# A change to a kernel

A Trainium2 kernel in Tile. Each change is traced through the code before it is run; then its result is given, and at the end why.

## The inputs

The reference program's inputs, by name, type and shape:

~~~text
x: float32 [625, 512]
src: int32 [20625]
dst: int32 [20625]
edge_type_4: int32 [20625]
edge_weight: float32 [20625]
L0_gnn_W_self: float32 [512, 512]
L0_gnn_b_self: float32 [512]
L0_gnn_W_rel: float32 [4, 512, 512]
L0_gnn_b_rel: float32 [4, 512]
L0_gnn_ln1_g: float32 [512]
L0_gnn_ln1_b: float32 [512]
L0_gnn_ln2_g: float32 [512]
L0_gnn_ln2_b: float32 [512]
L0_gnn_W_ffn1: float32 [512, 1024]
L0_gnn_b_ffn1: float32 [1024]
L0_gnn_W_ffn2: float32 [1024, 512]
L0_gnn_b_ffn2: float32 [512]
~~~

## The kernel

This version passes the check below. Parts that the changes do not touch are left out, as marked.

~~~python
from contextlib import ExitStack
import math
import concourse.bass as bass
import concourse.tile as tile
from concourse import mybir
from concourse.masks import make_identity
from concourse._compat import with_exitstack
F32 = mybir.dt.float32
F32R = mybir.dt.float32r
I32 = mybir.dt.int32
BF16 = mybir.dt.bfloat16
AF = mybir.ActivationFunctionType
ALU = mybir.AluOpType
P = 128
EG = 3
# ... lines 16 to 22 stand in the diff
        def edge_of(node, sign):
            q = min(node, n_nodes) / n_nodes
            return node * per_node + sign * (4.0 * math.sqrt(n_free * q * (1.0 - q)) + 1.0)
        self.window = []
        for j in range(n_tiles):
            lo = max((n for n in range(n_nodes) if edge_of(n, 1) <= j * P), default=0)
            hi = min((n for n in range(n_nodes) if edge_of(n, -1) > j * P + P - 1), default=n_nodes)
            self.window.append((lo, hi))
        self.gap = nb * P - n_nodes
        self.gap_at = 2 * P - 1
        self.first = [b * P - (self.gap if b > 1 else 0) for b in range(nb)]
        self.rows = [(self.gap - 1 if b == 2 else 0, P - (b == 1)) for b in range(nb)]
        inner = [j for j in range(n_tiles) if set(self.blocks_of(j)) <= set(range(1, nb - 1))]
        self.group0, self.groups = inner[0], len(inner) // EG
        for j in range(self.group0, self.group0 + EG * self.groups, EG):
            self.window[j:j + EG] = [(self.window[j][0], self.window[j + EG - 1][1])] * EG
        self.s1, self.s8 = round(P / per_node), round(8 * P / per_node)
        starts = [self.s8 * (j // 8) + self.s1 * (j % 8) for j in range(n_tiles)]
        self.base = min(w[0] - s for w, s in zip(self.window, starts))
        self.width = max(w[1] - s for w, s in zip(self.window, starts)) - self.base
        self.starts = [s + self.base for s in starts]
        self.blocks = [self.blocks_of(j) for j in range(n_tiles)]
        self.window = [(self.row(lo), self.row(hi - 1) + 1) for lo, hi in self.window]
    def blocks_of(self, j):
        lo, hi = self.window[j]
        return list(range(self.row(lo) // P, self.row(hi - 1) // P + 1))
    def row(self, node):
        return node + (self.gap if node >= self.gap_at else 0)
    def lines(self):
        outer = [(b, [j for j, bs in enumerate(self.blocks) if bs == [b]]) for b in (0, len(self.first) - 1)]
        return [(b, t[0], min(len(t), most)) for (b, t), most in zip(outer, LINES)]
ORDER = []
class Plan:
# ... lines 56 to 61 left out
    def op(self, engine, us, fn, after=(), take=(), give=(), lag=0.08, rank=None, order=False, level=None):
# ... lines 63 to 67 left out
        o.after = [(a, a.us if order and a.engine == engine else a.us + (0.0 if a.engine == engine == "PE" else a.lag))
                   for a in after if a is not None]
        o.n, o.at, o.nexts, o.buffers = len(self.ops), None, [], {}
        for a, _ in o.after:
# ... lines 72 to 82 left out
    def written(self):
        unused, done = {k: list(n) for k, n in self.tiles.items()}, set()
        for n in ORDER:
            o = self.ops[n]
            assert all(a in done for a, _ in o.after)
# ... lines 88 to 90 left out
            for k, of, at in ((*g, 0)[:3] for g in o.give if not isinstance(g, str)):
                unused[k].append(of.buffers[k][at] if isinstance(of, Plan.Op) else of)
# ... lines 93 to 95 left out
    def times(self):
        left, order, t = list(self.ops), [], 0.0
        free, buffers, back = {"POOL": 3.9, "DVE": 1.2}, dict(self.buffers), []
# ... lines 99 to 101 left out
        while left:
# ... lines 103 to 115 left out
            for o in can.values():
# ... lines 117 to 123 left out
                for k in o.give:
                    k, of, at = (k, None, 0) if isinstance(k, str) else (*k, 0)[:3]
                    back.append((t + o.us + o.lag, k, of.buffers[k][at] if isinstance(of, Plan.Op) else of))
# ... lines 127 to 129 left out
            if not can:
                times = [e[0] for e in back] + list(free.values())
                times += [max(a.at + d for a, d in o.after) for o in left
                          if o.after and all(a.at is not None for a, _ in o.after)]
# ... lines 134 to 136 left out
def gnn_layer(ctx, tc, x, edges, edge_line, edge_groups, w_self, w_rel, w_ffn1, w_ffn2, rows_in, bf_in, out, n_edges):
    nc = tc.nc
    N, D = out.shape
    R = w_rel.shape[0]
    F = w_ffn1.shape[2]
    NT = edges.shape[2]
    NB = -(-N // P)
    NP = NB * P
# ... lines 145 to 147 left out
    ep = EdgePlan(N, NT, n_edges - N, NB)
    plan = ep.blocks
    NC = R * NB
    HOTS = 8
    OUTER = (0, NB - 1)
    tiles_of = {b: [j for j in range(NT) if plan[j] == [b]] for b in OUTER}
# ... lines 154 to 157 left out
    const = ctx.enter_context(tc.tile_pool(name="const", bufs=1))
    work = ctx.enter_context(tc.tile_pool(name="work", bufs=2))
    dram = ctx.enter_context(tc.tile_pool(name="dram", bufs=1, space=bass.MemoryType.DRAM))
    ps = ctx.enter_context(tc.tile_pool(name="ps", bufs=1, space=bass.MemoryType.PSUM))
    ps_acc = ctx.enter_context(tc.tile_pool(name="ps_acc", bufs=1, space=bass.MemoryType.PSUM))
    ps_one = ctx.enter_context(tc.tile_pool(name="ps_one", bufs=1, space=bass.MemoryType.PSUM))
    ps_add = ctx.enter_context(tc.tile_pool(name="ps_add", bufs=1, space=bass.MemoryType.PSUM))
    mid = ctx.enter_context(tc.tile_pool(name="mid", bufs=1))
# ... lines 166 to 169 left out
        n = given.get(kind, 0)
        if laid_out and laid_out[0].now is not None and kind in laid_out[0].now:
            n = next(laid_out[0].now[kind])
        else:
            given[kind] = (n + 1) % len(own_buffers[kind])
        return own_buffers[kind][n]
    early_stack = ctx.enter_context(ExitStack())
    early = early_stack.enter_context(tc.tile_pool(name="early", bufs=1))
    xs = const.tile([P, NB, D], F32, name="xs")
    brel_bc = early.tile([P, R * D], F32, name="brel_bc")
    rows = const.tile([P, 5 * D], F32, name="rows")
    bf2_bc = early.tile([P, D], F32, name="bf2_bc")
    ed = const.tile([P, 4, NT], I32, name="ed")
    ws_sb = const.tile([P, KD, D], F32, name="ws_sb")
    bf = const.tile([P, KF + KD], F32, name="bf")
    bf1 = bf[:, :KF]
    w1_sb = const.tile([P, KD, F], F32, name="w1_sb")
    w2_sb = const.tile([P, KF, D], F32, name="w2_sb")
    def load_x(b0, b1):
        nc.sync.dma_start(xs[:, b0:b1, :], x[ep.first[b0]:ep.first[b0] + (b1 - b0) * P, :].rearrange("(b p) d -> p b d", p=P))
    def load_wr(r, ks=((0, KD),)):
        wr_sb.setdefault(r, None)
        if wr_sb[r] is None:
            wr_sb[r] = early.tile([P, KD, D], F32, tag="wr", name=f"wr_{r}", bufs=2)
        for k0, k1 in ks:
            nc.sync.dma_start(wr_sb[r][:, k0:k1, :],
                              w_rel[r, :, k0:k1, :])
    wr_sb = {}
    zeros = const.tile([P, D], BF16, name="zeros")
    nc.vector.memset(zeros, 0.0)
    lines = ep.lines()
    line, cells = [], []
# ... lines 202 to 212 stand in the diff
    def load_rows(to, n0, n1):
        nc.sync.dma_start(to, bass.AP(tensor=rows_in.tensor, offset=rows_in.offset + n0,
                                      ap=[[0, P], [1, n1 - n0]]))
    nc.scalar.dma_start(xs[:, 0, D // 2:], x[:P, D // 2:])
    nc.sync.dma_start(xs[:, 0, :D // 2], x[:P, :D // 2])
    load_wr(0, [(0, 1)])
# ... lines 219 to 230 stand in the diff
    load_rows(brel_bc[:, D:], D, R * D)
    load_rows(rows, R * D, (R + 5) * D)
    load_rows(bf2_bc, (R + 5) * D, (R + 6) * D)
    def later_loads(r):
        if r == 0:
            load_wr(2)
            clear_cells(1)
            nc.sync.dma_start(ws_sb, w_self)
            nc.sync.dma_start(bf, bf_in)
        if r == 1:
            load_wr(3)
            nc.sync.dma_start(w1_sb, w_ffn1)
        if r == 2:
            nc.sync.dma_start(w2_sb, w_ffn2)
    bself_bc, g1_bc, b1_bc, g2_bc, b2_bc = (
        rows[:, i * D:(i + 1) * D] for i in range(5))
    ident = const.tile([P, P], F32, name="ident")
    make_identity(nc, ident)
    ones = const.tile([P, 1], F32, name="ones")
    nc.vector.memset(ones, 1.0)
    gelu_of = const.tile([P, 1], F32, name="gelu_of")
    GROUP0, GROUPS = ep.group0, ep.groups
    INNER = NB - len(OUTER)
    xw = const.tile([P, 5, INNER], F32, name="xw")
    x_cols = const.tile([P, INNER, EG, 3], F32, name="x_cols")
    x_on = const.tile([P, INNER, EG - 1], F32, name="x_on")
    x_step = const.tile([P, INNER, EG], F32, name="x_step")
    x_row = const.tile([P, INNER], I32, name="x_row")
    x_one = const.tile([P, 4, INNER], F32, name="x_one")
    x_hots = const.tile([P, INNER, P], F32R, name="x_hots")
    x_group = const.tile([P, INNER], I32, name="x_group")
    x_edges = const.tile([P, INNER, EG, 4], I32, name="x_edges")
# ... lines 263 to 268 left out
    before = early.tile([P, P], F32, name="before")
    all_ones = early.tile([P, P], F32, name="all_ones")
    half = const.tile([P, 1], F32, name="half")
    nc.vector.memset(half, -0.5)
    node_row = const.tile([P, NP], F32, name="node_row")
    nc.gpsimd.iota(node_row, pattern=[[1, NP]], base=0, channel_multiplier=0,
# ... lines 275 to 291 left out
    def rsqrt_pow(t):
        v, y = t[:, 0:1], t[:, 1:2]
        nc.gpsimd.tensor_tensor(y, v, half, op=ALU.pow)
        return y
# ... lines 296 to 300 left out
    def transposed(dest, in_, name):
        n = dest.shape[1]
        nc.scalar.copy(dest, turn(in_, name, n)[:, :n, :])
    z = const.tile([P, NB, D], F32, name="z")
    own_buffers["T"] = [const.tile([P, KD, P + 1], F32, name=f"T_{b}") for b in range(NB)]
    hT = [t[:, :, :P] for t in own_buffers["T"]]
    rx = const.tile([P, NB, 3], F32, name="rx")
    def pre_norm(i, mean):
        for c in (slice(0, D // 2), slice(D // 2, D)) if i == 0 else (slice(0, D),):
            nc.vector.tensor_scalar(z[:, i, c], xs[:, i, c], mean, 0.0, op0=ALU.subtract, op1=ALU.max)
        nc.vector.tensor_scalar(rx[:, i, 0:1], var_of[i], EPS, None, op0=ALU.add)
        rsqrt_pow(rx[:, i, :])
    junk = ps_acc.tile([P, D], F32, tag="acc", name="junk")
    def centre_x(i):
        nc.scalar.activation(junk, xs[:, i, :], AF.Copy, accum_out=rx[:, i, 0:1])
        nc.scalar.activation(rx[:, i, 2:3], rx[:, i, 0:1], AF.Copy, scale=-1.0 / D)
        nc.scalar.activation(z[:, i, :], xs[:, i, :], AF.Relu, bias=rx[:, i, 2:3])
    def spread_x(i):
        nc.scalar.activation(junk, xs[:, i, :], AF.Square, bias=rx[:, i, 2:3], accum_out=rx[:, i, 0:1])
        nc.scalar.activation(rx[:, i, 0:1], rx[:, i, 0:1], AF.Copy, scale=1.0 / D, bias=EPS)
    var_of = {}
    def x_stats(i):
        st = work.tile([P, 2 if i == 0 else 1, 6], F32, tag="bn", name=f"st_x{i}", bufs=HOTS)
        w = D // st.shape[1]
        for h in range(st.shape[1]):
# ... lines 326 to 338 left out
    def table_rows(r, i, between=None):
        c = r * NB + i
        cuts = (0, 3 * D // 4, D) if c == NC - 1 else (0, D)
        at = [slice(*h) for h in zip(cuts, cuts[1:])]
        p = [buffer("ps") for h in at]
        for p_, h in zip(p, at):
# ... lines 345 to 359 left out
        for p_, h in zip(p, at):
            made_row.append(nc.vector.scalar_tensor_tensor(m[:, h], p_[:, :h.stop - h.start], rx[:, i, 1:2],
                                           brel_bc[:, r * D + h.start:r * D + h.stop], op0=ALU.mult, op1=ALU.add).ins)
            stored.append(nc.sync.dma_start(table[row0:row0 + P, h], m[:, h]).ins)
    begun = set()
    def accumulate(b, rows_, of, scale):
        halves = [h for h in range(rows_.start // (P // 2), rows_.stop // (P // 2))]
        of_kind = [[h for h in halves if ((b, h) in begun) == k] for k in (False, True)]
        for k, hs in enumerate(of_kind):
            if hs:
                at = slice(hs[0] * (P // 2), (hs[-1] + 1) * (P // 2))
                nc.vector.scalar_tensor_tensor(z[at, b, :], of[at, :], scale[at, :], z[at, b, :] if k else bself_bc[at, :],
                                               op0=ALU.mult, op1=ALU.add)
                begun.update((b, h) for h in hs)
    def self_part(i):
        p = []
        def half_of(k0):
            if k0 == 0:
                p.append(buffer("ps"))
            for k in range(k0, k0 + KD // 2):
                nc.tensor.matmul(p[0], hT[i][:, k, :], ws_sb[:, k, :],
                                 start=(k == 0), stop=(k == KD - 1))
        def added():
            accumulate(i, slice(0, P), p[0], rx[:, i, 1:2])
        return (lambda: half_of(0)), (lambda: half_of(KD // 2)), added
    fl = const.tile([P, 3, NT], F32, name="fl")
    src_f, dst_f, typ_f = fl[:, 0, :], fl[:, 1, :], fl[:, 2, :]
    wgt = ed[:, 3, :].bitcast(F32)
    row_i = const.tile([P, NT], I32, name="row_i")
    node_i = early.tile([P, 2, NT], I32, name="node_i")
    shift = early.tile([P, 2, NT], F32, name="shift")
    n_out = const.tile([1, 1], I32, name="n_out")
    lim = early.tile([P, 4, NT], F32, name="lim")
    limits = []
# ... lines 394 to 405 stand in the diff
        nc.vector.tensor_tensor(lim[:, 0, :], dst_f, lim[:, 0, :], op=ALU.is_lt)
        nc.vector.tensor_tensor(lim[:, 1, :], dst_f, lim[:, 1, :], op=ALU.is_ge)
        nc.vector.tensor_scalar(lim[:, 3, :], lim[:, 2, :], float(ep.width), None, op0=ALU.is_ge)
        nc.vector.tensor_scalar(lim[:, 2, :], lim[:, 2, :], 0.0, None, op0=ALU.is_lt)
        cnt = const.tile([P, 1], F32, name="cnt")
        nc.vector.reduce_sum(cnt, lim.rearrange("p a t -> p (a t)"), axis=mybir.AxisListType.X)
        def total():
            pcnt = buffer("ps")
            nc.tensor.matmul(pcnt[0:1, 0:1], cnt, ones, start=True, stop=False)
            nc.tensor.matmul(pcnt[0:1, 0:1], x_missing, ones, start=False, stop=False)
            for i in range(2 * len(lines)):
                nc.tensor.matmul(pcnt[0:1, 0:1], far[:, i:i + 1], ones, start=False, stop=(i == 2 * len(lines) - 1))
            return lambda: nc.vector.tensor_copy(n_out, pcnt[0:1, 0:1])
        return total
    banked_blocks = [(b, j0 + m, n - m) for (b, j0, n), (_, _, m) in zip(outer, lines) if n > m]
    NE = sum(n for _, _, n in banked_blocks)
    GW = D // NC
    scattered_to = max(window(lines[1][0], lines[1][1] + k)[1] for k in range(lines[1][2]))
    outer_tiles = [(b, j) for b, j0, n in banked_blocks for j in range(j0, j0 + n)]
    bank_of = []
    for b, j in outer_tiles:
        lo, hi = window(b, j)
        if not bank_of or bank_of[-1][0] != b or hi - bank_of[-1][1] > GW:
            bank_of.append([b, lo, hi])
        else:
            bank_of.append(bank_of[-1])
            bank_of[-1][2] = hi
    key = mid.tile([P, 3, NE], F32, name="key")
    sums_w = {}
    key_row = node_row[:, :GW * NC]
    w2 = mid.tile([P, 2, NE], F32R, name="w2")
    def outer_columns():
        ki = key[:, 0:2, :].bitcast(I32)
        nc.vector.tensor_copy(fl, ed[:, 0:3, :])
        nc.vector.tensor_scalar(shift, fl[:, 0:2, :], float(ep.gap_at), float(ep.gap), op0=ALU.is_ge, op1=ALU.mult)
# ... lines 441 to 443 left out
        for b, j0, n in banked_blocks:
            to, at = slice(k, k + n), slice(j0, j0 + n)
            nc.vector.tensor_scalar(ki[:, 0, to], node_i[:, 0, at], P - 1, None, op0=ALU.bitwise_and)
            nc.vector.tensor_scalar(ki[:, 1, to], node_i[:, 0, at], 7, None, op0=ALU.logical_shift_right)
            nc.vector.tensor_scalar(key[:, 2, to], lim[:, 0, at], float(b * P), None, op0=ALU.max)
# ... lines 449 to 454 left out
        for _, j0, n in banked_blocks:
            to, at = slice(k, k + n), slice(j0, j0 + n)
            nc.vector.scalar_tensor_tensor(key[:, 1, to], typ_f[:, at], float(NB), key[:, 1, to],
                                           op0=ALU.mult, op1=ALU.add)
            k += n
        nc.vector.scalar_tensor_tensor(key[:, 1, :], key[:, 2, :], float(NC), key[:, 1, :],
                                       op0=ALU.mult, op1=ALU.add)
    bank = {}
    def empty_bank(k):
        b, n0, n1 = bank_of[k]
        p, t = bank[b, n0], mid.tile([P, D], F32, tag="sum", name=f"sum_{b}_{n0}", bufs=SUM)
# ... lines 466 to 491 left out
    def node_hots(k0, n, box):
        box["oh"] = buffer("os")
        nc.vector.tensor_tensor(box["oh"][:, :n, :], key[:, 0, k0:k0 + n].unsqueeze(2).to_broadcast([P, n, P]),
                                node_row[:, :P].unsqueeze(1).to_broadcast([P, n, P]), op=ALU.is_equal)
# ... lines 496 to 506 left out
    def weighted_hots(k0, n, box):
        box["ohw"] = buffer("ohw")
        for k in range(k0, k0 + n):
            for part in range(2):
                nc.scalar.activation(box["ohw"][:, k - k0, part, :], box["oh"][:, k - k0, :], AF.Copy,
                                     scale=w2[:, part, k:k + 1].bitcast(F32))
# ... lines 513 to 526 left out
    for b, _, n in lines:
# ... lines 528 to 530 left out
        for of, name in ((place, "place"), (found, "found"), (weight, "weight")):
            of.append((mid if name == "weight" else early).tile([P, n], F32, name=f"{name}_{b}"))
        cell.append(mid.tile([P, n], I32, name=f"cell_{b}"))
        line_f.append(early.tile([P, 3, n + 2 * NEAR + 1], F32, name=f"line_f{b}"))
        line_key.append(early.tile([P, n + 2 * NEAR + 1], F32, name=f"line_key{b}"))
    def sliding(t, at, n, w):
        return bass.AP(tensor=t.tensor, offset=t.offset + at, ap=[list(t.ap[0]), [1, n], [1, w]])
    def line_columns(i, e):
        b, _, n = lines[i]
        own = slice(NEAR, NEAR + n)
        up = early.tile([P, 2, n + 2 * NEAR + 1], F32, tag="line_up", name=f"line_up{b}", bufs=1)
        nc.vector.tensor_copy(line_f[i], line[i][:, 0:3, :])
        nc.vector.tensor_scalar(up, line_f[i][:, 0:2, :], float(ep.gap_at), float(ep.gap), op0=ALU.is_ge, op1=ALU.mult)
        nc.vector.tensor_add(line_f[i][:, 0:2, :], line_f[i][:, 0:2, :], up)
        s, d, t = (line_f[i][:, f, :] for f in range(3))
        nc.vector.scalar_tensor_tensor(t, t, float(NP), s, op0=ALU.mult, op1=ALU.add)
        nc.vector.scalar_tensor_tensor(line_key[i], t, 1024.0, d, op0=ALU.mult, op1=ALU.add)
        part = early.tile([P, n], F32, tag="line_s", name=f"line_s{b}", bufs=1)
        at = early.tile([P, n], F32, tag="line_t", name=f"line_t{b}", bufs=1)
        near, ok, to = 1.5 * 2.0 ** 23, found[i], place[i]
        e.tensor_scalar(part, s[:, own], 0.5 - P / 2, 1.0 / P, op0=ALU.add, op1=ALU.mult)
        e.tensor_scalar(at, d[:, own], float(b * P + P), None, op0=ALU.is_lt)
        e.tensor_scalar(part, part, near, None, op0=ALU.add)
        e.scalar_tensor_tensor(to, s[:, own], float(NC * P - 1), t[:, own], op0=ALU.mult, op1=ALU.add)
        e.tensor_scalar(part, part, -near, None, op0=ALU.add)
        e.scalar_tensor_tensor(ok, d[:, own], float(b * P), at, op0=ALU.is_ge, op1=ALU.mult)
        e.scalar_tensor_tensor(at, d[:, own], float(-b * P), spill[i], op0=ALU.add, op1=ALU.subtract)
        e.scalar_tensor_tensor(to, part, float(P - P * NC * P), to, op0=ALU.mult, op1=ALU.add)
        e.tensor_add(to, to, at)
        e.tensor_mul(to, to, ok)
    def line_check(i):
        b, _, n = lines[i]
        d = line_f[i][:, 1, :]
        junk = early.tile([P, 2, n], F32, tag="line_j", name=f"line_j{b}", bufs=1)
        for k, at in enumerate((2 * NEAR + 1, NEAR + 1)):
            nc.vector.scalar_tensor_tensor(junk[:, k, :], d[:, NEAR:NEAR + n], 0.0, d[:, at:at + n], op0=ALU.add,
                                           op1=(ALU.is_equal, ALU.is_gt)[k], accum_out=far[:, 2 * i + k:2 * i + k + 1])
    def line_sums(i, k0, k1):
        n, at, key = k1 - k0, slice(k0, k1), line_key[i]
        same = early.tile([P, PIECE, 2 * NEAR + 1], F32, tag="same", name=f"same_{i}_{k0}", bufs=1)[:, :n, :]
        own = key[:, NEAR + k0:NEAR + k1].unsqueeze(2).to_broadcast([P, n, 2 * NEAR + 1])
        nc.vector.tensor_tensor(same, sliding(key, k0, n, 2 * NEAR + 1), own, op=ALU.is_equal)
        earlier = early.tile([P, PIECE], F32, tag="earlier", name=f"earlier_{i}_{k0}", bufs=1)[:, :n]
        nc.vector.reduce_sum(earlier, same[:, :, :NEAR], axis=mybir.AxisListType.X)
        nc.vector.scalar_tensor_tensor(earlier, earlier, 0.0, place[i][:, at], op0=ALU.is_equal, op1=ALU.mult)
        nc.vector.tensor_add(cell[i][:, at], earlier, spill[i][:, at])
        nc.vector.tensor_tensor(same[:, :, NEAR:], same[:, :, NEAR:],
                                sliding(line[i][:, 3, :].bitcast(F32), NEAR + k0, n, NEAR + 1), op=ALU.mult)
        nc.vector.reduce_sum(weight[i][:, at], same[:, :, NEAR:], axis=mybir.AxisListType.X)
    scattered = [[] for _ in lines]
    idle = const.tile([P, 32], BF16, name="idle")
    def scatter(i, k):
        s = nc.gpsimd.indirect_dma_start(
            out=cells[i][:, :], out_offset=bass.IndirectOffsetOnAxis(ap=cell[i][:, k:k + 1], axis=0),
# ... lines 585 to 604 left out
    for b, _, _ in lines:
        sums_w[b] = const.tile([P, NC, P], F32, name=f"sums_w{b}")
    rdeg = const.tile([P, NB], F32, name="rdeg")
    W = ep.width
    starts = early.tile([P, -(-NT // 8), 8], F32, name="starts")
    nc.gpsimd.iota(starts, pattern=[[ep.s8, -(-NT // 8)], [ep.s1, 8]], base=ep.base, channel_multiplier=0,
                   allow_small_or_imprecise_dtypes=True)
    dst_mod = const.tile([P, NT], F32, name="dst_mod")
    deg_tiles = [*range(GROUP0, GROUP0 + EG * GROUPS, EG), *range(GROUP0), *range(GROUP0 + EG * GROUPS, NT)]
    ND = len(deg_tiles)
    deg_at = [(slice(0, GROUPS), None), (slice(GROUPS, GROUPS + GROUP0), slice(0, GROUP0)),
              (slice(GROUPS + GROUP0, ND), slice(GROUP0 + EG * GROUPS, NT))]
# ... lines 617 to 619 left out
    outer_blocks = [0, 1, NB - 2, NB - 1]
    outer_deg = const.tile([P, len(outer_blocks)], F32, name="outer_deg")
    def degree_columns():
        nc.vector.tensor_sub(lim[:, 2, :], dst_f, starts.rearrange("p a b -> p (a b)")[:, :NT])
        nc.vector.tensor_sub(lim[:, 2, :], lim[:, 2, :], shift[:, 1, :])
        nc.vector.tensor_copy(row_w, node_row[:, :W])
        nc.vector.memset(w3, 0.0)
        nc.vector.memset(w3[:, deg_at[0][0], 3], 1.0)
        whole, rest = early.tile([P, ND], F32, name="deg_w"), lim[:, 3, :ND]
        for to, of in deg_at:
            if of is None:
                nc.vector.tensor_copy(rel[:, to], grouped(lim[:, 2, :])[:, :, 0])
                nc.vector.reduce_sum(whole[:, to], wgt_1, axis=mybir.AxisListType.X)
                nc.vector.tensor_add(whole[:, to], whole[:, to], grouped(wgt)[:, :, 0])
            else:
                nc.vector.tensor_copy(rel[:, to], lim[:, 2, of])
                nc.vector.tensor_copy(whole[:, to], wgt[:, of])
# ... lines 637 to 644 left out
    def group_columns():
        first = grouped(dst_f)[:, :, 0:1].to_broadcast([P, GROUPS, EG - 1])
        middle = grouped(dst_f)[:, :, EG // 2:EG // 2 + 1].to_broadcast([P, GROUPS, EG])
# ... lines 648 to 653 left out
        nc.vector.tensor_scalar(before, node_row[:, :P], xw[:, 4, 0:1], None, op0=ALU.is_gt)
# ... lines 655 to 657 left out
        for b, p, row in ((1, P - 1, ep.row(2 * P - 1)), (2, low - 1, 3 * P), (3, None, None)):
            to = xw[:, 0, b - 1:b]
            nc.vector.tensor_scalar(to, xw[:, 4, 0:1], float(b * P), None, op0=ALU.add)
            if row is not None:
                nc.vector.tensor_scalar(xw[:, 2, b - 1:b], to, float(b * P + p), float(row - b * P - p),
                                        op0=ALU.is_equal, op1=ALU.mult)
                nc.vector.tensor_add(to, to, xw[:, 2, b - 1:b])
    def degree_hots(j0, nj, oc):
        nc.vector.tensor_tensor(oc, rel[:, j0:j0 + nj].unsqueeze(2).to_broadcast([P, nj, W]),
                                row_w.unsqueeze(1).to_broadcast([P, nj, W]), op=ALU.is_equal)
        return j0, nj, oc
    pdeg = {}
    def degree_sums(j0, nj, oc):
        for j in range(j0, j0 + nj):
            s = ep.starts[deg_tiles[j]]
            lo, hi = max(s, 0), min(s + W, NP)
            for q in range(lo // D, (hi - 1) // D + 1):
# ... lines 675 to 679 left out
                nc.tensor.matmul(pdeg[q][:4, a - q * D:z_ - q * D], w3[:, j, :], oc[:, j - j0, a - s:z_ - s],
# ... lines 681 to 711 left out
    counts = const.tile([P, NB - 1], F32, name="counts")
# ... lines 713 to 719 left out
    def load_first_edges():
        for b in range(INNER):
            nc.gpsimd.indirect_dma_start(
                out=x_edges[:, b, :, :].rearrange("p q f -> p (q f)"), out_offset=None, in_=edge_groups[:, :],
                in_offset=bass.IndirectOffsetOnAxis(ap=x_group[:, b:b + 1], axis=0))
    def first_rows():
        wait_for(nc.vector.tensor_copy(x_cols, x_edges[:, :, :, 0:3]), made_row[-1:], "behind the last row")
        for f in range(2):
            nc.vector.tensor_scalar(x_step, x_cols[:, :, :, f], float(ep.gap_at), float(ep.gap), op0=ALU.is_ge, op1=ALU.mult)
            nc.vector.tensor_add(x_cols[:, :, :, f], x_cols[:, :, :, f], x_step)
        of_node = xw[:, 0, :]
        nc.vector.tensor_tensor(x_on, x_cols[:, :, 1:, 1], of_node.unsqueeze(2).to_broadcast([P, INNER, EG - 1]),
                                op=ALU.is_equal)
        nc.vector.tensor_tensor(xw[:, 2, :], x_cols[:, :, 0, 1], of_node, op=ALU.not_equal)
        nc.vector.tensor_mul(x_on, x_on, xw[:, 2, :].unsqueeze(2).to_broadcast([P, INNER, EG - 1]))
        nc.vector.scalar_tensor_tensor(x_step, x_cols[:, :, :, 2], float(NP), x_cols[:, :, :, 0], op0=ALU.mult, op1=ALU.add)
        chosen(x_row, x_step, x_one[:, 0, :])
    def chosen(to, of, t):
        nc.vector.tensor_sub(t, of[:, :, 0], of[:, :, 2])
        nc.vector.tensor_mul(t, t, x_on[:, :, 0])
        nc.vector.tensor_add(to, t, of[:, :, 2])
    def first_found():
# ... lines 742 to 744 left out
        for b in range(1, NB - 1):
            nc.vector.tensor_scalar(dst[:, b - 1:b], dst[:, b - 1:b], float(-b * P), None, op0=ALU.add)
        nc.vector.scalar_tensor_tensor(ok, dst, 0.0, ok, op0=ALU.is_ge, op1=ALU.mult)
        nc.vector.scalar_tensor_tensor(ok, dst, float(P), ok, op0=ALU.is_lt, op1=ALU.mult, accum_out=x_found)
# ... lines 749 to 751 left out
        nc.vector.tensor_tensor(x_hots, dst.unsqueeze(2).to_broadcast([P, INNER, P]),
                                node_row[:, :P].unsqueeze(1).to_broadcast([P, INNER, P]), op=ALU.is_equal)
    def first_degrees():
        nc.vector.tensor_mul(x_on, x_on, x_edges[:, :, 1:, 3].bitcast(F32))
        nc.vector.reduce_sum(x_deg, x_on, axis=mybir.AxisListType.X)
        nc.vector.tensor_add(rdeg[:, 1:NB - 1], rdeg[:, 1:NB - 1], x_deg)
        nc.vector.tensor_scalar(rdeg, rdeg, 1.0, None, op0=ALU.max)
        nc.vector.reciprocal(rdeg, rdeg)
    def degree_end():
# ... lines 761 to 763 left out
        def spread_rows():
            pr = buffer("ps")
            for b in range(NB):
                nc.tensor.transpose(pr[:, 4 * b:4 * b + 4], dg[:, ep.first[b]:ep.first[b] + P], ident[:4, :4])
            sums = pr[:, :4 * NB].rearrange("p (b k) -> p b k", k=4)
            nc.vector.memset(counts, 0.0)
            for b in range(NB - 1):
                lo, hi = ep.rows[b]
                nc.vector.scalar_tensor_tensor(counts[:hi, b:b + 1], xw[:hi, 4, 0:1], float(lo), sums[:hi, b, 3:4],
# ... lines 773 to 775 left out
    def rsqrt_steps(box, first, on="DVE"):
        def col(j):
            return box["t"][:, j:j + 1]
        def guess():
            v, y = col(0), col(1)
            nc.vector.tensor_scalar(y.bitcast(I32), v.bitcast(I32), 1, None, op0=ALU.logical_shift_right)
            nc.vector.tensor_scalar(y.bitcast(I32), y.bitcast(I32), -1.0, float(0x5F3759DF - 2 ** 31),
                                    op0=ALU.mult, op1=ALU.add)
        def improve(three):
            v, y, a = col(0), col(1), col(2)
            if on == "ACT":
                nc.scalar.activation(a, y, AF.Square)
                nc.scalar.activation(a, a, AF.Copy, scale=v, bias=-three)
                nc.scalar.activation(y, a, AF.Copy, scale=y)
# ... lines 790 to 795 left out
    def pow_step(got):
        return [("r3", "POOL", POW, lambda: rsqrt_pow(got["t"]), ["mean"])]
    def first_norm(zi, name, got, halves=False, root="DVE"):
# ... lines 799 to 806 left out
        def scaled():
            got["x1"] = zi
            for c in (slice(0, D // 2), slice(D // 2, D)) if halves else (slice(0, D),):
# ... lines 810 to 823 left out
    def feed_forward(x1T_b, box, members, name, halves=False, first=False, root="DVE", low=0):
# ... lines 825 to 832 left out
        def act(f):
            if first:
                nc.scalar.activation(bf1[:, f:f + 1], pus[f][:, nn:nn + 1], AF.Identity, bias=bf1[:, f:f + 1], scale=-1.0)
            nc.scalar.activation(box["gT"][:, f, low:nn], pus[f][:, low:nn], AF.Gelu, bias=bf1[:, f:f + 1])
        def down(i):
            at, zi, xi, store = members[i]
            n = at.stop - at.start
            cols = [slice(*c) for c in zip(cuts, cuts[1:])] if halves else [slice(0, D)]
            po, got = {}, {}
            def part(h, f0, f1):
                c = cols[h]
                w = c.stop - c.start
                if f0 == 0:
                    po[h] = buffer("ps")
                for f in range(f0, f1):
                    nc.tensor.matmul(po[h][:n, :w], box["gT"][:, f, at], w2_sb[:, f, c],
                                     start=(f == 0), stop=(f == KF - 1))
            def summed(h):
                c = cols[h]
                if h == 0:
                    got["y"] = buffer("ow")
                    got["st"] = work.tile([P, 2, 6], F32, tag="bn", name=f"st_y{name}_{i}", bufs=HOTS)
# ... lines 855 to 859 left out
            def mean_():
                got["mean"], got["t"] = aggregate(got["st"][:, :len(cols), :], f"y{name}_{i}", root == "POOL")
# ... lines 862 to 865 left out
            def scaled():
                for c in (slice(0, 5 * D // 8), slice(5 * D // 8, D)) if halves else cols:
                    nc.vector.scalar_tensor_tensor(got["y"][:, c], got["a"][:, c], got["t"][:, 1:2], xi[:, c],
                                                   op0=ALU.mult, op1=ALU.add)
                    store(got["y"], c)
            n_f = 4 if halves else 2
            parts = [(h, f, f + n_f, n_f * 0.87 * (cols[h].stop - cols[h].start) / D, lambda h=h, f=f: part(h, f, f + n_f))
                     for h in range(len(cols)) for f in range(0, KF, n_f)]
            norm = []
            for h in range(len(cols)):
                w = (cols[h].stop - cols[h].start) / D
                norm.append((f"y{h}", "DVE", 0.69 * w, lambda h=h: summed(h),
                             [f"po{h}", "z"] + ([f"y{h - 1}"] if h else [])))
                norm.append((f"st{h}", "DVE", 0.70 * w, lambda h=h: stats_(h), [f"y{h}"]))
            norm.append(("mean", "DVE", 0.38, mean_, [f"st{h}" for h in range(len(cols))]))
            norm += [] if halves else pow_step(got) if root == "POOL" else rsqrt_steps(got, "mean", root)
            norm.append(("a", "DVE", 0.75, centred, ["mean"]))
            norm += root_steps(got, "mean") if halves else []
            norm.append(("scaled", "DVE", 0.9 if halves else 0.76, scaled, ["a", "r3"]))
            norm.append(("stored", "SP", 0.0, None, ["scaled"]))
            return parts, norm
        return [(lambda f=f: up(f), lambda f=f: act(f)) for f in range(KF)], [down(i) for i in range(len(members))]
    def store_block(b, o, c):
        (lo, hi), at = ep.rows[b], ep.first[b]
        whole = hi if hi - lo == P else lo + (hi - lo) // 16 * 16
        nc.sync.dma_start(out[at + lo:at + whole, c], o[lo:whole, c])
        if whole < hi:
            nc.scalar.dma_start(out[at + whole:at + hi, c], o[whole:hi, c])
    DG = 15
    MS = 10
    SPINS = 4
    OD = 4
    OD1 = 3
    OH = 3
    SUM = 3
# ... lines 901 to 907 stand in the diff
    GATHER = 1.26
    SLACK = 1.2
# ... lines 910 to 921 stand in the diff
    later_groups = [(a, min(2, NE - a)) for a in range(0, NE, 2)]
    pieces = [(0, 0, FIRST_PIECE)]
    for i, (_, _, n) in enumerate(lines):
        pieces += [(i, k, min(k + PIECE, n)) for k in range(0 if i else FIRST_PIECE, n, PIECE)]
    columns = []
    own_buffers.update(od1=[mid.tile([P, GW * NC], F32R, name=f"od1_{i}") for i in range(OD1)],
                       os=[mid.tile([P, 2, P], F32, name=f"os_{i}") for i in range(2)],
                       od=[mid.tile([P, OD_W * NC], F32R, name=f"od_{i}") for i in range(OD)],
                       ohw=[mid.tile([P, 2, 2, P], F32R, name=f"ohw_{i}") for i in range(OH)])
    pre_box = {}
    def pre_hots(i):
        pre_box[i] = {}
        node_hots(*later_groups[i], pre_box[i])
        weighted_hots(*later_groups[i], pre_box[i])
    def next_columns():
        i, k0, k1 = pieces.pop(0)
        line_sums(i, k0, k1)
        columns.extend((i, k) for k in range(k0, k1))
    with tc.manual_schedule(engines={PE, DVE, ACT, mybir.EngineType.Pool}):
        nc.scalar.activation(gelu_of, ones, AF.Gelu)
        group_constants()
        warm = ps_one.tile([P, D], F32, tag="one", name="warm")
        for _ in range(WARM):
            nc.tensor.matmul(warm[:, :176], zeros[:, :P], zeros[:, :176], start=True, stop=True)
# ... lines 946 to 953 stand in the diff
                step = r * NB + i
                def next_transposed():
                    transposed(hT[i + 1], z[:, i + 1, :], f"h{i + 1}")
                table_rows(r, i, next_transposed if r == 0 and i + 1 < NB else None)
                while hots and (hots[0][0] + 3 <= step or step == DEGREES_AT):
# ... lines 959 to 974 stand in the diff
                if step == COLUMNS_OF_EDGES_AT:
                    outer_columns()
                    edge_columns()
                if step == GROUPS_AT:
                    group_columns()
                    degree_columns()
                if step in DEGREE_HOTS_AT:
                    j0, nj = chunks[DEGREE_HOTS_AT.index(step)]
                    hots.append((step, degree_hots(j0, nj, early.tile([P, nj, W], BF16, tag="oc", name=f"oc_{j0}", bufs=2))))
                if step in OUTER_HOTS_AT:
                    j0, nj = outer_chunks[OUTER_HOTS_AT.index(step)]
                    degree_hots(j0, nj, outer_hots[:, j0 - GROUPS:j0 - GROUPS + nj, :])
                if step in ADDS_AT:
                    for b in range(*((0, 2), (2, 4), (4, NB))[ADDS_AT.index(step)]):
                        nc.vector.tensor_add(xs[:, b, :], xs[:, b, :], b2_bc)
                if step == SELF_AT:
                    for k in range(KD):
                        w_k = ws_sb[:, k, k * P:(k + 1) * P]
                        nc.vector.tensor_add(w_k, w_k, ident)
                if step in HOTS_AT:
                    pre_hots(HOTS_AT.index(step))
                if (r, i) == (3, 0):
                    for g_bc in (g1_bc, g2_bc):
                        nc.scalar.mul(g_bc, g_bc, 1.0 / RS)
                    nc.vector.tensor_add(b1_bc, b1_bc, bf2_bc)
                if step == DEGREES_AT:
                    spread_rows = degree_end()
                if step == SPREAD_AT:
                    spread_rows()
                    for k in range(len(lines)):
                        line_check(k)
                if step == FIRST_AT:
                    first_edges()
                    load_first_edges()
                if step == R * NB - 3:
                    total_outside = count_outside()
            later_loads(r)
        assert not columns
        assert not pieces and len(DEGREE_HOTS_AT) == len(chunks)
# ... lines 1014 to 1016 left out
    for j in range(NT):
        if len(plan[j]) > 1 or plan[j][0] not in OUTER:
            of_sum.setdefault(tuple(plan[j]), []).append(j)
    inner = [b for b in range(NB) if b not in OUTER]
    inner = [*inner[:1], *inner[:0:-1]]
    order_of = sorted(of_sum, key=lambda bs: (not set(bs) & set(OUTER), -bs[0] if set(bs) & set(OUTER) else
                                              inner.index(bs[0]) if len(bs) == 1 else 0.5 + 0.1 * bs[0]))
# ... lines 1024 to 1026 left out
    for kind, count in (("eh", EH), ("el", EL)):
        own_buffers[kind] = [edge.tile([P, D], F32R, name=f"{kind}_{i}", bufs=1) for i in range(count)]
# ... lines 1029 to 1033 left out
    todo = Plan(dict(tr=0, acc=1, one=1), in_turn)
# ... lines 1035 to 1037 left out
    rows_of_first = op("DVE", 2.2, first_rows, after=[op("cells", FIRSTS, None)], rank=(0.3,), level=0.2)
# ... lines 1039 to 1045 left out
    def read_outside():
        at_["outside"] = nc.values_load(n_out[0:1, 0:1], min_val=0, max_val=4 * P * NT)
# ... lines 1048 to 1055 left out
    adds = {b: [] for b in range(NB)}
    absorbed = op("POOL", 0.1, after_stores, rank=(0, -1))
    def gather(j, ms):
        ms[j] = buffer("ms")
        nc.gpsimd.indirect_dma_start(
            out=ms[j], out_offset=None, in_=table[:, :],
            in_offset=bass.IndirectOffsetOnAxis(ap=row_i[:, j:j + 1], axis=0))
    def first_row(j, ms, box):
        box["sum"] = buffer("add")
        nc.scalar.activation(box["sum"], ms[j], AF.Copy, scale=wgt_g[:, (j - GROUP0) // EG, 0:1])
# ... lines 1066 to 1075 left out
    def high_of_row(j, ms, box):
        box["high"] = buffer("eh")
        nc.scalar.activation(box["high"], ms[j], AF.Copy, scale=weight_of(j))
# ... lines 1079 to 1084 left out
        to = box["sum"]
# ... lines 1086 to 1089 left out
    def edge_hots(bs, units, ohs, parts):
# ... lines 1091 to 1093 left out
        d, row = (dst_f, node_row[:, bs[0] * P:(bs[0] + 1) * P]) if len(bs) == 1 else (dst_mod, node_row[:, :P])
# ... lines 1095 to 1103 left out
        nc.vector.tensor_tensor(
            ohs[0][:, :ng, :], d.unsqueeze(2).to_broadcast([P, ng, P]),
            row.unsqueeze(1).to_broadcast([P, ng, P]), op=ALU.is_equal)
    def edge_sum(bs, first, last, q, ohs, of):
        if first:
            acc[bs] = ps_acc.tile([P, D], F32, tag="acc", name=f"acc{bs[0]}_{len(bs)}")
        w, of = ohs[0][:, q, :], of()
        nc.tensor.matmul(acc[bs], w.bitcast(F32) if of.dtype == F32 else w, of, start=first, stop=last)
# ... lines 1112 to 1122 left out
    def gather_first(b, ms):
        ms[-b] = buffer("ms")
        nc.gpsimd.indirect_dma_start(
            out=ms[-b], out_offset=None, in_=table[:, :],
            in_offset=bass.IndirectOffsetOnAxis(ap=x_row[:, b - 1:b], axis=0))
    def add_to(b, of, rows_):
        accumulate(b, rows_, of(), rdeg[:, b:b + 1])
    def spin(n):
        p = ps_one.tile([P, D], F32, tag="one", name="spin")
        for _ in range(n):
# ... lines 1133 to 1138 left out
    for bs in order_of:
# ... lines 1140 to 1147 left out
        if len(bs) == 1:
# ... lines 1149 to 1155 left out
            products(bs, passes, False, b - 1, [x_hots], box, None, dict(high=high_op, low=h, hots=first_ready),
                     dict(high=[], low=[("eh", high_op), ("el", h)]), rank)
            n += 1
        for k, unit in enumerate(units):
# ... lines 1160 to 1176 left out
            for q, (j, g) in enumerate(zip(unit, got)):
# ... lines 1178 to 1197 left out
            m = products(bs, passes, end, k - k0, ohs, box, unit[0], dict(high=high_op, low=h, hots=hots_op) if parts else dict(sum=h, hots=hots_op),
                         dict(high=[], low=[("eh", high_op), ("el", h)] + back) if parts else dict(sum=[("ms", got[-1])] + back), rank,
                         hots_uses if unit is some[-1] else [])
            hots_uses.append(m)
            if bs == order_of[-1] and k + SPINS >= len(units):
                for _ in range(3 if end else 1):
                    op("PE", 0.55, lambda: spin(5), after=[m], take=["one"], give=["one"], rank=rank, level=9)
        m_, m = m, None
        for q, b in enumerate(bs):
            half_ = slice(0, P) if len(bs) == 1 else slice(H, P) if q == 0 else slice(0, H)
# ... lines 1208 to 1210 left out
    def chunk_load(b, c, n):
        t = const.tile([P, CH, D], F32, tag="tr", name=f"tr_{b}_{c}", bufs=LA)
# ... lines 1213 to 1218 left out
    landed = op("cells", CELLS, None)
    banked, before_ = [op("SP", 0.3, lambda: load_sums(1), after=[landed, sum_op], lag=6.5, rank=(0, -1))], None
    for i, (k0, n_) in enumerate(later_groups):
# ... lines 1222 to 1234 left out
        for k in range(k0, k0 + n_):
# ... lines 1236 to 1242 left out
            if last:
                steps = {}
                e = op("DVE", 0.38, lambda k=k, steps=steps: (steps.update(zip("ac", empty_bank(k))), steps["a"]()),
# ... lines 1246 to 1265 left out
    for b in OUTER:
        adds[b].append(op("DVE", 0.75, lambda b=b: add_to(b, lambda: acc[b,], slice(0, P)),
# ... lines 1268 to 1278 left out
    for b in range(NB):
# ... lines 1280 to 1289 left out
        for k0, k1 in parts_:
            t = op("PE", 0.46 / len(parts_), lambda got=got, p=p, b=b, k0=k0, k1=k1: p.update(
                {k0: turn(got["x1"][:, k0 * P:k1 * P], f"x1_{b}_{k0}", k1 - k0)}),
# ... lines 1293 to 1302 left out
    for blocks in together:
        members, n = [], 0
        last = blocks == together[-1]
        for b in blocks:
            nb_ = P
            members.append((slice(n, n + nb_), z[:, b, :], xs[:, b, :], lambda o, c, b=b: store_block(b, o, c)))
# ... lines 1309 to 1327 left out
        for i, (parts, norm) in enumerate(downs):
            made, d, po_op = {}, d_last, {}
            behind = down_last
            for h, f0, f1, us, fn in parts:
                d = op("PE", us, fn, after=gel[f0:f1] + [d, behind], take=["ps"] if f0 == 0 else [],
                       give=[("gT", up_0)] if f1 == KF and h == parts[-1][0] else [], rank=None)
# ... lines 1334 to 1349 left out
    met = dict.fromkeys(("od1", "od", "ohw"), 0)
# ... lines 1351 to 1354 left out
    with tc.If(at_["outside"] > 0):
        NG = N // NB
        dg = const.tile([P, NB], F32, name="dg_all")
# ... lines 1358 to 1360 left out
        with tc.For_i(0, NT, 1) as j:
            gi = const.tile([P, 1], I32, name="gi")
            nc.vector.tensor_copy(gi, row_i[:, bass.ds(j, 1)])
            gw = const.tile([P, 2], F32, name="gw")
            nc.vector.tensor_copy(gw[:, 0:1], ed[:, 1, bass.ds(j, 1)])
            nc.vector.tensor_copy(gw[:, 1:2], wgt[:, bass.ds(j, 1)])
            gm = buffer("ow")
            nc.gpsimd.indirect_dma_start(
                out=gm, out_offset=None, in_=table[:, :],
                in_offset=bass.IndirectOffsetOnAxis(ap=gi[:, 0:1], axis=0))
            go = own_buffers["gT"][0].rearrange("p f q -> p (f q)")[:, :NP]
            nc.vector.tensor_scalar(go, node_row, gw[:, 0:1], gw[:, 1:2],
                                    op0=ALU.is_equal, op1=ALU.mult)
            pd = buffer("ps")
            for b in range(NB):
# ... lines 1376 to 1379 left out
            nc.vector.tensor_add(dg[:NG], dg[:NG], pd[:NG, :NB])
        nc.vector.tensor_scalar(dg, dg, 1.0, None, op0=ALU.max)
        nc.vector.reciprocal(dg, dg)
        with tc.For_i(0, NB, 1) as b:
            xb = buffer("ms")
            nc.sync.dma_start(xb, x[bass.ds(b * NG, P), :])
# ... lines 1386 to 1388 left out
            rsqrt_pow(rt)
# ... lines 1390 to 1399 left out
            nc.vector.tensor_copy(rd, dg[:, bass.ds(b, 1)])
            ext = buffer("ms")
            nc.vector.tensor_copy(ext, z[:, bass.ds(b, 1), :].rearrange("p b d -> p (b d)"))
            nc.vector.scalar_tensor_tensor(zb, ext, rd, zb, op0=ALU.mult, op1=ALU.add)
            got = {}
            for _, _, _, step, _ in first_norm(zb, "again", got):
                step()
# ... lines 1407 to 1409 left out
            ups, downs = feed_forward(
                lambda: x1T_, box,
                [(slice(0, P), zb, xb, lambda o, c: nc.sync.dma_start(out[bass.ds(b * NG, NG), :], o[:NG]))], "again")
# ... lines 1413 to 1415 left out
            for parts, norm in downs:
                for *_, step in parts:
                    step()
                for _, _, _, step, _ in norm:
                    if step:
                        step()
# ... lines 1422 to 1425 left out
def kernel(**inputs):
# ... lines 1427 to 1431 left out
    n_nodes = a["x"].shape[0]
    n_edges = a["src"].shape[0]
    nt = -(-n_edges // P)
    def tiled(v, fill):
        v = _np.concatenate([v, _np.full(nt * P - n_edges, fill, v.dtype)])
        v = v.reshape(nt, P).copy()
        at = slice(ep.group0, ep.group0 + EG * ep.groups)
# ... lines 1439 to 1450 left out
    edge_line = []
    for _, j0, n in ep.lines():
        part = slice(j0 * P, min((j0 + n) * P, n_edges))
        room = n * P + 2 * NEAR + 1 - (part.stop - part.start)
        edge_line.append(_np.stack([
            _np.concatenate([fill[:NEAR], v[part], fill[NEAR:]]) for v, fill in (
# ... lines 1457 to 1459 left out
    edge_line = _np.concatenate(edge_line, axis=1)
    x = _np.concatenate([a["x"], _np.zeros((-n_nodes % P, a["x"].shape[1]), a["x"].dtype)])
    rows = _np.concatenate([a[k].reshape(-1) for k in _ROWS])[None]
    bf = _np.ascontiguousarray(_np.concatenate([a[k].reshape(-1, P).T for k in ("L0_gnn_b_ffn1", "L0_gnn_b_ffn2")], axis=1))
    for k in _WS:
        w = a[k].reshape(*a[k].shape[:-2], -1, P, a[k].shape[-1])
        a[k] = _np.ascontiguousarray(_np.moveaxis(w, -2, -3))
    arrays, args = {}, []
    for name, v in [("x", x), ("edges", edges), ("edge_line", edge_line), ("edge_groups", edge_groups), *((k, a[k]) for k in _WS), ("rows", rows), ("bf", bf)]:
        arrays[f"in_{name}_dram"] = v
        args.append(nc.dram_tensor(f"in_{name}_dram", v.shape, mybir.dt.from_np(v.dtype), kind="ExternalInput").ap())
    for i, (shape, dtype) in enumerate(_OUTS):
        dt = mybir.dt.from_np(_np.dtype(dtype))
        args.append(nc.dram_tensor(f"out_{i}_dram", shape, dt, kind="ExternalOutput").ap())
# ... lines 1474 to 1477 left out
~~~

## The check

Each version is built for the chip and then run in the instruction-level simulator with its race detector on. The run must end, and the outputs must be finite and agree with the reference within bounds. A version can fail by a data race, a semaphore race, a deadlock, NaN or inf, wrong values, a read of memory that it has not written, or a refusal by the build. The simulator fills memory that was never written with NaN and refuses most reads of bytes that still belong to an earlier tile. Tile gives a tile its slot at its first write; tiles of one tag take their slots in the order in which the code first writes them, while other ready work may be reordered; a deadlock over slots is found when the kernel is built. The race detector takes semaphore waits and drains, with what follows from them, as order. Queue order serves between TensorE's matmuls and transposes, except in the row-tile case below; on another engine it does not order a compute instruction's write after an earlier compute instruction's read, whatever the distance. It also counts as data races, when nothing orders them, two engines on one PSUM bank and 32-partition quadrant, reads included; two matmuls from different row tiles of one tiling mode into one bank and quadrant; and two Pool instructions in which different Q7 cores both read or both write the same 16 partitions, the cores being counted from each operand's start partition. A wait on an engine's compute instruction covers its earlier compute instructions. Most reads of SBUF or PSUM bytes last written under another tensor's name are refused, padding included.

## Change 1, to the kernel above

~~~diff
--- before.py
+++ after.py
@@ -16,7 +16,7 @@
 NEAR = 63
 PAUSE = 200
 PIECE = 8
-LINES = 999, 15
+LINES = 999, 13
 class EdgePlan:
     def __init__(self, n_nodes, n_tiles, n_free, nb):
         per_node = 1.0 + n_free / n_nodes
@@ -202,11 +202,12 @@
     for b, _, n in lines:
         line.append(early.tile([P, 4, n + 2 * NEAR + 1], I32, name=f"line_{b}"))
         cells.append(dram.tile([P * NC * P + P * n, 1], F32, name=f"cells_{b}"))
-    def load_line(i):
+    def load_line(i, f0=0, f1=4):
         at = sum(n * P + 2 * NEAR + 1 for _, _, n in lines[:i])
         n = lines[i][2]
-        nc.sync.dma_start(line[i], bass.AP(tensor=edge_line.tensor, offset=edge_line.offset + at,
-                                           ap=[[n, P], [edge_line.shape[1], 4], [1, n + 2 * NEAR + 1]]))
+        nc.sync.dma_start(line[i][:, f0:f1, :],
+                          bass.AP(tensor=edge_line.tensor, offset=edge_line.offset + f0 * edge_line.shape[1] + at,
+                                  ap=[[n, P], [edge_line.shape[1], f1 - f0], [1, n + 2 * NEAR + 1]]))
     def clear_cells(i):
         nc.sync.dma_start(cells[i][:P * NC * P, :].rearrange("(p c n) o -> p c (n o)", p=P, n=D // 2),
                           zeros.bitcast(F32).unsqueeze(1).to_broadcast([P, 2 * NC * P // D, D // 2]))
@@ -219,12 +220,14 @@
     load_wr(0, [(1, 2)])
     load_x(1, 2)
     load_wr(0, [(2, 3)])
-    load_line(0)
     load_wr(0, [(3, 4)])
+    load_line(0, 0, 3)
     load_x(2, 3)
     load_rows(brel_bc[:, :D], 0, D)
-    load_x(3, NB)
+    load_line(0, 3, 4)
+    load_x(3, 4)
     clear_cells(0)
+    load_x(4, NB)
     nc.sync.dma_start(ed, edges)
     load_wr(1)
     load_line(1)
@@ -394,12 +397,10 @@
     for j in range(NT):
         b0, b1 = plan[j][0], plan[j][-1]
         limits.append(window(b0, j) if b0 == b1 == OUTER[1] else (b0 * P, (b1 + 1) * P))
-    def set_limits(a):
-        j0 = 0
-        for j in range(1, NT + 1):
-            if j == NT or limits[j][a] != limits[j0][a]:
-                nc.scalar.activation(lim[:, a, j0:j], node_row[:, :j - j0], AF.Copy, scale=0.0, bias=float(limits[j0][a]))
-                j0 = j
+    def set_limits(a, of=slice(None)):
+        at = [j for j in range(1, NT) if limits[j][a] != limits[j - 1][a]]
+        for j0, j in [*zip([0, *at], [*at, NT])][of]:
+            nc.scalar.activation(lim[:, a, j0:j], node_row[:, :j - j0], AF.Copy, scale=0.0, bias=float(limits[j0][a]))
     def edge_columns():
         nc.vector.scalar_tensor_tensor(row_i, typ_f, float(NP), src_f, op0=ALU.mult, op1=ALU.add)
     def count_outside():
@@ -901,7 +902,7 @@
     WARM = 24
     EH, EL = 4, 3
     LAND, LATE = 3.6, ((8, 3.5), (56, 2.5), (120, 0.5))
-    HOTS_AT, SELF_AT, ADDS_AT = (13, 14, 16), 13, (15, 17, 18)
+    HOTS_AT, SELF_AT, ADDS_AT = (14, 15, 16), 15, (5, 9, 16)
     OHS = 3
     OW = 4
     GT = 2
@@ -910,12 +911,12 @@
     LATER = 0.3
     WHOLE = 3
     POW, ROOTS = 0.9, (("ACT", "ACT", "POOL", "ACT", "ACT"), ("ACT",) * 5)
-    CELLS, FIRSTS = 1.5, 5.0
+    CELLS, FIRSTS = 4.0, 0.5
     FIRST_PIECE = 4
-    COLUMNS_AT, LINE_AT, DEGREE_HOTS_AT = (0, 1, 4, 7, 10, 11, 13), 8, (9, 12)
-    COLUMNS_OF_EDGES_AT, GROUPS_AT, LOAD_AT, LIMITS_AT = 5, 6, 15, (4, 6)
-    DEGREES_AT, SPREAD_AT, FIRST_AT, OUTER_HOTS_AT = 14, 16, 17, (15, 16)
-    NORM_AT, ROOT_AT = ((0, 2), (1, 3), (2, 4)), ((1, 2), (2, 3), (3, 4))
+    COLUMNS_AT, LINE_AT, DEGREE_HOTS_AT = (0, 1, 4, 7, 10, 11, 13), 8, (5, 6)
+    COLUMNS_OF_EDGES_AT, GROUPS_AT, LOAD_AT, LIMIT_CUT = 2, 3, 15, 18
+    DEGREES_AT, SPREAD_AT, FIRST_AT, OUTER_HOTS_AT = 9, 11, 13, (6, 8)
+    NORM_AT, ROOT_AT = ((0, 2), (1, 3), (2, 4)), ((1, 2, 3), (3, 3, NB))
     chunks = [(j0, min(DG, GROUPS - j0)) for j0 in range(0, GROUPS, DG)]
     ODG = -(-(ND - GROUPS) // len(OUTER_HOTS_AT))
     outer_chunks = [(j0, min(ODG, ND - j0)) for j0 in range(GROUPS, ND, ODG)]
@@ -946,8 +947,10 @@
         pre_norm(0, x_stats(0))
         pre_norm(1, x_stats(1))
         hots = []
+        set_limits(0, slice(LIMIT_CUT))
         for k, n in ((0, 1), (1, 1), (2, 2)):
             transposed(hT[0][:, k:k + n, :], z[:, 0, k * P:(k + n) * P], f"h0_{k}")
+        set_limits(0, slice(LIMIT_CUT, None))
         line_columns(0, nc.vector)
         for r in range(R):
             for i in range(NB):
@@ -959,16 +962,17 @@
                     degree_sums(*hots.pop(0)[1])
                 if step in dict(NORM_AT):
                     centre_x(dict(NORM_AT)[step])
-                if step in dict(ROOT_AT):
-                    spread_x(dict(ROOT_AT)[step])
-                    rsqrt_pow(rx[:, dict(ROOT_AT)[step], :])
-                if step in LIMITS_AT:
-                    set_limits(LIMITS_AT.index(step))
+                for _, b0, b1 in (a for a in ROOT_AT if a[0] == step):
+                    for b in range(b0, b1):
+                        spread_x(b)
+                    nc.gpsimd.tensor_tensor(rx[:, b0:b1, 1], rx[:, b0:b1, 0], half.to_broadcast([P, b1 - b0]), op=ALU.pow)
+                    if b1 == NB:
+                        set_limits(1)
                 if step == LINE_AT:
                     line_columns(1, nc.vector)
                 if step in COLUMNS_AT:
                     next_columns()
-                for _ in range(2 if step < 3 else len(columns)):
+                for _ in range((1, 2, 4)[step] if step < 3 else len(columns)):
                     scatter(*columns.pop(0))
                 if step == LOAD_AT:
                     load_sums(0)
~~~

### Trace

**Step 1. The hunks in order.**
- `LINES = 999, 13`: lengths of `line`, `cells`, `cell`, `spill`, `far` for the last block; `banked_blocks`, `NE`, `key`, `w2`, `bank_of` grow.
- `load_line(i, f0, f1)`: the line DMA may be cut by field.
- Load order: `load_line(0, 0, 3)`, `load_line(0, 3, 4)`, `load_x(3, 4)`, `load_x(4, NB)`.
- `set_limits(a, of)`: ACT writes to `lim[:, a, ...]`, cut by segment.
- `HOTS_AT`, `SELF_AT`, `ADDS_AT` moved: `key`, `ws_sb`, `xs`.
- `CELLS`, `FIRSTS`, `DEGREE_HOTS_AT`, `COLUMNS_OF_EDGES_AT`, `GROUPS_AT`, `DEGREES_AT`, `SPREAD_AT`, `FIRST_AT`, `OUTER_HOTS_AT`, `LIMIT_CUT`, and `ROOT_AT` with triples.
- `set_limits(0, ...)` twice before the step loop.
- Step body: `spread_x` over a range, one Pool `pow` over `rx[:, b0:b1, 1]`, `set_limits(1)` when `b1 == NB`; scatter counts `(1, 2, 4)`.

**Step 2. Line length.** Do the pieces still empty? For the last block, 13 columns cut by `PIECE = 8` give 0..8 and 8..13, two pieces; 15 gave 0..8 and 8..15, also two. `COLUMNS_AT` keeps seven entries, so `assert not pieces` sees the same count. `NE` grows by two if the block has at least 15 tiles, and `later_groups` is formed from `NE`.

**Step 3. Split load.** For fields 0..3 the offset is `at` and the destination is `line[0][:, 0:3, :]`. For field 3 the offset is `3 * edge_line.shape[1] + at`, with one field counted. Together they write the same bytes as before. `line_columns` reads `line[i][:, 0:3, :]`, and `line_sums` reads field 3 later; Tile orders each read behind its DMA. `load_x(3, 4)` and `load_x(4, NB)` cover blocks 3 and up once.

**Step 4. Scatters.** Step 0 adds 4 columns and pops 1, leaving 3. Step 1 adds 8, pops 2, leaves 9. Step 2 pops 4, leaves 5. Step 3 pops all 5. No pop meets an empty list.

**Step 5. Limits.** Are all segments of `lim[:, 0, :]` written before `outer_columns` at step 2? `[*zip([0, *at], [*at, NT])]` lists every segment; `slice(18)` and `slice(18, None)` partition it, and both calls stand before the loop. The input `node_row` is filled by the Pool iota above. `lim[:, 1, :]` is written at step 3 and read by `count_outside` at `R * NB - 3`. That order holds.

**Step 6. What is NB?** `first` columns are made for `b` in 1, 2, 3 in `xw[:, 0, b - 1:b]`, with `INNER = NB - len(OUTER)`. The previous `NORM_AT`, kept here, centres blocks 2, 3, 4, and blocks 0 and 1 use `pre_norm`. So `NB` is 5 and the steps of `r = 0` are 0 to 4.

**Step 7. The roots, by hand.** Column 1 of `rx` has these printed writers: `rsqrt_pow(rx[:, i, :])` in `pre_norm` for blocks 0 and 1, and the new Pool `tensor_tensor` in the step loop. `centre_x` writes columns 0 and 2, and `spread_x` writes column 0. Does each block's column 1 exist before its reader? The reader is in `table_rows`: `scalar_tensor_tensor(m[:, h], p_[...], rx[:, i, 1:2], ...)`. In the step body `table_rows(r, i, ...)` stands above the `ROOT_AT` code.
- Step 0: row for block 0, root from `pre_norm`; then `centre_x(2)`.
- Step 1: row for block 1; then `centre_x(3)`; triple `(1, 2, 3)` does `spread_x(2)` and the pow for block 2.
- Step 2: row for block 2 reads a written root; then `centre_x(4)`. No triple starts with 2.
- Step 3: row for block 3 is issued first and reads `rx[:, 3, 1:2]`. Only afterwards does triple `(3, 3, NB)` run `spread_x(3)`, `spread_x(4)` and the pow into `rx[:, 3:5, 1]`.
- Step 4: row for block 4 reads a root written at step 3.

The old pair `(2, 3)` wrote block 3's root in step 2, one step ahead of its reader. The new table has lost that lead.

**Step 8. Could something close this?** Tile derives dependencies from the written order, so the later pow becomes a write after the read, and never a producer of it. The Vector reader waits for its matmul but for no write of `rx[:, 3, 1]`. `rx` is a `const` tile of its own shape, already holding its slot through blocks 0 and 1, so neither allocation nor the build need object. Lines 345 to 359 of `table_rows` are left out; the printed reader names `r`, `h`, `p_` and `i` in the same body. A late reader could only hide in those lines, which cannot be judged. The old timing, each root exactly one step ahead, agrees with an immediate read.

**Step 9. The Pool operand form.** `rx[:, b0:b1, 1]` is `[P, 2]` fp32 with an element step of 3, and `half.to_broadcast([P, 2])` matches in shape. Both lie in SBUF, which Pool can reach. `set_limits(1)` writes only `lim`, disjoint from `rx`.

**Step 10. Remaining moves.** `hots` from steps 5 and 6 are used at steps 8 and 9, with two `oc` buffers. Outer hots at 6 and 8 precede `degree_end` at 9. `shift`, read by `degree_columns` at step 3, is written at step 2. `line_check(1)` at 11 follows `line_columns(1)` at 8. `ADDS_AT` first changes `xs` at step 5, after the last `spread_x` at 3. `SELF_AT` 15 follows the `ws_sb` load issued after step 4. `pre_hots` at 14 reads `key` made from step 2. `FIRST_AT` 13 follows the counts at 11. None opens a gap in the printed lines.

**Step 11. Weighing.** The read at step 3 is fixed by written order and occurs on every schedule. `rx[:, 3, 1]` still holds the fill of never-written memory when the Vector instruction takes it as its scalar. The NaN would go into `m` and the table, but that is the consequence of the unwritten read, which comes first. The forecast is a read of memory never written, with NaN as the nearest other description. The main doubt is the omitted part of `table_rows`.

Verdict before the run: it reads memory that it has not written, or goes out of bounds (chance of passing: 13 in 100).

### Result

The version read memory that it had not written, or went out of bounds.

~~~text
RuntimeError: Attempt to read data for sbuf tensor rx_159 (id: 48) accessed memory that's uninitialized
~~~

## Trying a fix

Step 7 of the trace already found it. The message's `rx_159` (id 48) is the tile `rx`, and the unwritten bytes are `rx[:, 3, 1:2]`, whose only writer comes from the triple `(3, 3, NB)`. The pair must start at step 2, which keeps its shared `pow`.

~~~diff
--- before.py
+++ after.py
@@ -917,5 +917,5 @@
     COLUMNS_OF_EDGES_AT, GROUPS_AT, LOAD_AT, LIMIT_CUT = 2, 3, 15, 18
     DEGREES_AT, SPREAD_AT, FIRST_AT, OUTER_HOTS_AT = 9, 11, 13, (6, 8)
-    NORM_AT, ROOT_AT = ((0, 2), (1, 3), (2, 4)), ((1, 2, 3), (3, 3, NB))
+    NORM_AT, ROOT_AT = ((0, 2), (1, 3), (2, 4)), ((1, 2, 3), (2, 3, NB))
     chunks = [(j0, min(DG, GROUPS - j0)) for j0 in range(0, GROUPS, DG)]
     ODG = -(-(ND - GROUPS) // len(OUTER_HOTS_AT))
~~~

At step 2 `centre_x(4)` stands before the `ROOT_AT` loop, and block 3 was centred at step 1, so both `spread_x` calls read written columns and both roots precede their rows at steps 3 and 4. `set_limits(1)` also moves to step 2, still before `count_outside`. The remaining risk is a second fault that the first one hid, in the moved steps, the longer `key` part or left-out lines. Chance of passing: 77 in 100.

The patched version passed the check.

The run confirms that moving this one entry cures the fault (the patched version was not run on a chip). It gives up only the placement of block 4's root and `set_limits(1)` at step 3. "must start at step 2" is too strong: a split into `(2, 3, 4), (3, 4, NB)` also puts block 3's root first. The message names `rx_159` but no column, and "only writer" holds for the printed lines. No hunk was tested alone.

## Why change 1 failed

Most reads, this Vector instruction's scalar operand among them, need every byte written before: the rule comes from the check, the order from the code. Tile builds dependencies in written order, so a later root cannot be the reader's producer. Before the change, the pair `(2, 3)` wrote block 3's root one step ahead. A chip (not run) has no such refusal: it would scale block 3's rows for relation 0 by whatever SBUF held.

The trace in hindsight. Step 7 decided it, and it holds. Step 1 wrongly counts `far` among the lengths that `LINES` changes: its printed uses take two columns per line, `2 * i + k` and `range(2 * len(lines))`, whatever the number of tiles in a line. The forecast did not rest on this. Step 8 left open whether lines 345 to 359 of `table_rows` could delay the reader; the message on `rx` and the pass with only that entry moved settle that the order of the roots was the fault. Step 6 inferred `NB` = 5 from `xw` and `NORM_AT`; the result fits. The pass of the patched version also supports the closings of steps 2 to 5, 9 and 10 within the check, since the repair keeps those edits, though `set_limits(1)` moves with the root to step 2.

To carry over. When a table of step numbers that places producers in an unrolled loop is merged or shifted, list for each block the step that writes its value and the step that reads it, and within one step compare the order of the lines.
